# PSUM bank choice for the routing counts in the tail of the attention phase, where the last output projection and the expert phase overlap

A Trainium2 kernel in raw Bass, reviewed for correctness before it was run.

## The reference

~~~python
import numpy as np
import jax
import jax.numpy as jnp
def _softmax(x, axis=-1):
    return jax.nn.softmax(x, axis=axis)
def _gelu(x):
    return jax.nn.gelu(x, approximate=True)
def _silu(x):
    return jax.nn.silu(x)
def _sigmoid(x):
    return jax.nn.sigmoid(x)
def _layernorm(x, axis=-1, eps=1e-05):
    m = jnp.mean(x, axis=axis, keepdims=True)
    v = jnp.var(x, axis=axis, keepdims=True)
    return (x - m) / jnp.sqrt(v + eps)
def _scatter_add(tgt, idx, src, axis=0):
    return tgt.at[idx].add(src)
def _segment_sum(src, seg, n):
    return jax.ops.segment_sum(src, seg, n)
kernel_name = 'mk_hybrid_d1_jaxref_r8_787530'
def setup_inputs(seed: int=0):
    np.random.seed(seed)
    _w = jnp.asarray
    def _L0_attn_a_setup():
        import jax, jax.numpy as jnp
        import numpy as np
        HEADS = 16
        DIM_HEAD = 64
        key = jax.random.key(seed)
        k1, k2, k3, k4 = jax.random.split(key, 4)
        B, T, D = (4, 128, 128)
        x = jax.random.normal(k1, (B, T, D), dtype=jnp.float32)
        w_qkv = jax.random.normal(k2, (3 * HEADS * DIM_HEAD, D), dtype=jnp.float32) * (1.0 / np.sqrt(D))
        w_out = jax.random.normal(k3, (D, HEADS * DIM_HEAD), dtype=jnp.float32) * (1.0 / np.sqrt(HEADS * DIM_HEAD))
        rel_bias = jax.random.normal(k4, (2 * 128 - 1, HEADS), dtype=jnp.float32) * 0.02
        return {'x': x, 'w_qkv': w_qkv, 'w_out': w_out, 'rel_bias': rel_bias}
    _L0_attn_a_in = _L0_attn_a_setup()
    def _L0_attn_b_setup():
        import jax, jax.numpy as jnp
        import numpy as np
        B, T, C = (64, 32, 128)
        N_HEAD, HEAD_SIZE, KV_RANK = (16, 64, 128)
        BLOCK_SIZE = 32
        key = jax.random.key(seed)
        ks = jax.random.split(key, 5)
        HD = N_HEAD * HEAD_SIZE
        def init(k, shape):
            fan_in = shape[0]
            bound = 1.0 / np.sqrt(fan_in)
            return jax.random.uniform(k, shape, jnp.float32, -bound, bound)
        return {'x': jax.random.normal(ks[0], (B, T, C), jnp.float32), 'w_kv_down': init(ks[1], (C, KV_RANK)), 'w_kv_up': init(ks[2], (KV_RANK, 2 * HD)), 'w_q': init(ks[3], (C, HD)), 'w_out': init(ks[4], (HD, C))}
    _L0_attn_b_in = _L0_attn_b_setup()
    def _L0_ffn_setup():
        import jax, jax.numpy as jnp
        import numpy as np
        B, S, D, F, E = (4, 256, 128, 512, 8)
        LN_EPS = 1e-05
        key = jax.random.key(seed)
        ks = jax.random.split(key, 6)
        sc = 0.02
        return {'x': jax.random.normal(ks[0], (B, S, D), dtype=jnp.float32), 'Wr': jax.random.normal(ks[1], (D, E), dtype=jnp.float32) * sc, 'br': jnp.zeros((E,), jnp.float32), 'ln_g': jnp.ones((D,), jnp.float32), 'ln_b': jnp.zeros((D,), jnp.float32), 'W1': jax.random.normal(ks[2], (E, D, F), dtype=jnp.float32) * sc, 'b1': jnp.zeros((E, F), jnp.float32), 'W2': jax.random.normal(ks[3], (E, F, D), dtype=jnp.float32) * sc, 'b2': jnp.zeros((E, D), jnp.float32)}
    _L0_ffn_in = _L0_ffn_setup()
    _d = {'L0_attn_a_x': _L0_attn_a_in['x'], 'L0_attn_a_w_qkv': _L0_attn_a_in['w_qkv'], 'L0_attn_a_w_out': _L0_attn_a_in['w_out'], 'L0_attn_a_rel_bias': _L0_attn_a_in['rel_bias'], 'L0_attn_b_w_kv_down': _L0_attn_b_in['w_kv_down'], 'L0_attn_b_w_kv_up': _L0_attn_b_in['w_kv_up'], 'L0_attn_b_w_q': _L0_attn_b_in['w_q'], 'L0_attn_b_w_out': _L0_attn_b_in['w_out'], 'L0_ffn_Wr': _L0_ffn_in['Wr'], 'L0_ffn_br': _L0_ffn_in['br'], 'L0_ffn_ln_g': _L0_ffn_in['ln_g'], 'L0_ffn_ln_b': _L0_ffn_in['ln_b'], 'L0_ffn_W1': _L0_ffn_in['W1'], 'L0_ffn_b1': _L0_ffn_in['b1'], 'L0_ffn_W2': _L0_ffn_in['W2'], 'L0_ffn_b2': _L0_ffn_in['b2']}
    _x0 = _d['L0_attn_a_x']
    _d['L0_attn_a_x'] = jax.random.normal(jax.random.fold_in(jax.random.key(seed), 1), (8, 256, 128), dtype=_x0.dtype)
    del _x0
    return _d
def reference(L0_attn_a_x, L0_attn_a_w_qkv, L0_attn_a_w_out, L0_attn_a_rel_bias, L0_attn_b_w_kv_down, L0_attn_b_w_kv_up, L0_attn_b_w_q, L0_attn_b_w_out, L0_ffn_Wr, L0_ffn_br, L0_ffn_ln_g, L0_ffn_ln_b, L0_ffn_W1, L0_ffn_b1, L0_ffn_W2, L0_ffn_b2):
    def _L0_attn_a_ref(x, w_qkv, w_out, rel_bias):
        import jax, jax.numpy as jnp
        import numpy as np
        HEADS = 16
        DIM_HEAD = 64
        b, t, _ = x.shape
        h, dh = (HEADS, DIM_HEAD)
        scale = dh ** (-0.5)
        qkv = x @ w_qkv.T
        qkv = qkv.reshape(b, t, dh, 3, h).transpose(3, 0, 4, 1, 2)
        q, k, v = (qkv[0], qkv[1], qkv[2])
        scores = jnp.einsum('bhid,bhjd->bhij', q, k) * scale
        rel = jnp.arange(t)[None, :] - jnp.arange(t)[:, None] + (t - 1)
        bias = rel_bias[rel]
        scores = scores + bias.transpose(2, 0, 1)[None]
        attn = jax.nn.softmax(scores, axis=-1)
        out = jnp.einsum('bhij,bhjd->bhid', attn, v)
        out = out.transpose(0, 2, 1, 3).reshape(b, t, h * dh)
        return out @ w_out.T
    def _L0_attn_b_ref(x, w_kv_down, w_kv_up, w_q, w_out):
        import jax, jax.numpy as jnp
        import numpy as np
        B, T, C = (64, 32, 128)
        N_HEAD, HEAD_SIZE, KV_RANK = (16, 64, 128)
        BLOCK_SIZE = 32
        Bx, Tx, Cx = x.shape
        HD = N_HEAD * HEAD_SIZE
        latent_kv = x @ w_kv_down
        kv = latent_kv @ w_kv_up
        k, v = (kv[..., :HD], kv[..., HD:])
        k = k.reshape(Bx, Tx, N_HEAD, HEAD_SIZE)
        v = v.reshape(Bx, Tx, N_HEAD, HEAD_SIZE)
        q = (x @ w_q).reshape(Bx, Tx, N_HEAD, HEAD_SIZE)
        scale = HEAD_SIZE ** (-0.5)
        att = jnp.einsum('bqhd,bkhd->bhqk', q, k) * scale
        causal = jnp.tril(jnp.ones((Tx, Tx), dtype=bool))
        att = jnp.where(causal, att, -jnp.inf)
        att = jax.nn.softmax(att, axis=-1)
        y = jnp.einsum('bhqk,bkhd->bqhd', att, v)
        y = y.reshape(Bx, Tx, HD)
        return y @ w_out
    def _L0_ffn_ref(x, Wr, br, ln_g, ln_b, W1, b1, W2, b2):
        import jax, jax.numpy as jnp
        import numpy as np
        B, S, D, F, E = (4, 256, 128, 512, 8)
        LN_EPS = 1e-05
        tokens_shape = x.shape[:-1]
        xt = x.reshape(-1, x.shape[-1])
        router_logits = xt @ Wr + br
        router_probs = jax.nn.softmax(router_logits, axis=-1)
        gates = jnp.max(router_probs, axis=-1, keepdims=True)
        idx = jnp.argmax(router_probs, axis=-1)
        onehot = jax.nn.one_hot(idx, E, dtype=xt.dtype)
        mu = jnp.mean(xt, axis=-1, keepdims=True)
        var = jnp.mean(jnp.square(xt - mu), axis=-1, keepdims=True)
        xn = (xt - mu) * jax.lax.rsqrt(var + LN_EPS) * ln_g + ln_b
        h = jnp.einsum('te,td,edf->tf', onehot, xn, W1) + b1[idx]
        h = jax.nn.relu(h)
        y = jnp.einsum('te,tf,efd->td', onehot, h, W2) + b2[idx]
        y = y * gates
        return y.reshape(tokens_shape + (y.shape[-1],))
    x = L0_attn_a_x
    x = x + _L0_attn_a_ref(_layernorm(x, axis=-1), L0_attn_a_w_qkv, L0_attn_a_w_out, L0_attn_a_rel_bias)
    x = x + _L0_ffn_ref(_layernorm(x, axis=-1), L0_ffn_Wr, L0_ffn_br, L0_ffn_ln_g, L0_ffn_ln_b, L0_ffn_W1, L0_ffn_b1, L0_ffn_W2, L0_ffn_b2)
    x = x + _L0_attn_b_ref(_layernorm(x, axis=-1), L0_attn_b_w_kv_down, L0_attn_b_w_kv_up, L0_attn_b_w_q, L0_attn_b_w_out)
    x = x + _L0_ffn_ref(_layernorm(x, axis=-1), L0_ffn_Wr, L0_ffn_br, L0_ffn_ln_g, L0_ffn_ln_b, L0_ffn_W1, L0_ffn_b1, L0_ffn_W2, L0_ffn_b2)
    return x
_drawn_inputs = setup_inputs
def setup_inputs(seed=0):
    import zlib
    import numpy as np
    out = dict(_drawn_inputs(seed))
    spreads = {'L0_ffn_br': (0.0, 0.1),
     'L0_ffn_ln_g': (1.0, 0.6),
     'L0_ffn_ln_b': (0.0, 2.0),
     'L0_ffn_b1': (0.0, 0.725),
     'L0_ffn_b2': (0.0, 0.1)}
    factors = {'L0_attn_a_rel_bias': 29.236, 'L0_attn_b_w_q': 8.0}
    for name, (base, spread) in spreads.items():
        noise = np.random.default_rng([zlib.crc32(name.encode()), seed]).standard_normal(out[name].shape)
        drawn = base * np.exp(spread * noise) if base else spread * noise
        out[name] = jnp.asarray(drawn.astype(out[name].dtype))
    for name, factor in factors.items():
        out[name] = (out[name] * factor).astype(out[name].dtype)
    return out
~~~

## The kernel before

This version deadlocked:

~~~text
DeadlockException: Deadlock detected!
simulate(): machine quiescent with 11 timeline(s) still parked — deadlock:
  core 0 I-10498: parked on SemWait { wait: SyncWait { sync_type: semaphore, id: 163, ant_name: Some("t_cnt"), wait_mode: sem_ge_imm, wait_value: Some(4), wait_reg: None }, receive_overhead_ns: 4 }
  core 0 I-13471: parked on SemWait { wait: SyncWait { sync_type: semaphore, id: 179, ant_name: Some("a_cnt"), wait_mode: sem_ge_imm, wait_value: Some(4), wait_reg: None }, receive_overhead_ns: 7 }
  core 0 I-13473: parked on DeviceAcquire { device: Engine { engine: DVE, component: WAIT_STAGE }, role: OTHER, parts: DeviceParts { mask: 65535, mode: 0 } }
  core 0 I-13474: parked on DeviceAcquire { device: Engine { engine: DVE, component: WAIT_STAGE }, role: OTHER, parts: DeviceParts { mask: 65535, mode: 0 } }
  core 0 I-13476: parked on DeviceAcquire { device: Engine { engine: DVE, component: WAIT_STAGE }, role: OTHER, parts: DeviceParts { mask: 65535, mode: 0 } }
  core 0 I-13478: parked on DeviceAcquire { device: Engine { engine: DVE, component: WAIT_STAGE }, role: OTHER, parts: DeviceParts { mask: 65535, mode: 0 } }
  core 0 I-13480: parked on DeviceAcquire { device: Engine { engine: DVE, component: WAIT_STAGE }, role: OTHER, parts: DeviceParts { mask: 65535, mode: 0 } }
  core 0 I-16073: parked on SemWait { wait: SyncWait { sync_type: semaphore, id: 157, ant_name: Some("t_pv"), wait_mode: sem_ge_imm, wait_value: Some(64), wait_reg: None }, receive_overhead_ns: 0 }
[cut]
~~~

Parts that the change does not touch are left out, as marked.

~~~python
from contextlib import ExitStack
import numpy as np
import concourse.bass as bass
from concourse import mybir
F32 = mybir.dt.float32
F32R = mybir.dt.float32r
I32 = mybir.dt.int32
U32 = mybir.dt.uint32
ALU = mybir.AluOpType
ACT = mybir.ActivationFunctionType
AX = mybir.AxisListType.X
NT = 16
NB = 8
NE = 8
NU = 8 * NB
CH = ((0, 12), (12, 16))
REGS = tuple(128 * (b - a) + 128 for a, b in CH)
XROWS = tuple(NE * r + 7 * 128 for r in REGS)
NS = tuple(b - a + 7 for a, b in CH)
F_OF = (0, NS[0])
NF = sum(NS)
GROUPS = [(4 * g, min(4 * g + 4, NS[0])) for g in range(5)] + [(NS[0] + 4 * g, min(NS[0] + 4 * g + 4, NF)) for g in range(3)]
NG = len(GROUPS)
FIRST_OF = {a: g for g, (a, b) in enumerate(GROUPS)}
GROUP_OF = {n: g for g, (a, b) in enumerate(GROUPS) for n in range(a, b)}
BACK = ((0, 4), (4, 8), (8, 12), (12, 14), (14, 16))
BACK_OF = {j: g for g, (a, b) in enumerate(BACK) for j in range(a, b)}
NOWHERE = 1 << 20
EPS = 1e-5
BIG = 3.0e38
MASKED = 1.0e30
ROUTED = {1: (0, 4), 3: (4, 8), 5: (8, 12), 6: (12, 14), 7: (14, 16)}
ROUTE_NO = {b: r for r, b in enumerate(ROUTED)}
NR = len(ROUTED)
VALUES = {0: (0, 0), 1: (0, 1), 2: (0, 2), 4: (0, 3)}
for _b in range(1, NB):
    VALUES |= {8 * _b + 2 * _n - 2: (_b, _n) for _n in range(4)}
VALUE_NO = {v: i for i, v in enumerate(VALUES[s] for s in sorted(VALUES))}
NY = 8
NX = 24
BLOCKS = [[(k, min(16, r // 128 - k)) for k in range(0, r // 128, 16)] for r in XROWS]
FILLS = [16 * len(b) for b in BLOCKS]
D_W = 5 + 2 * NE
LAST = {NU + 1: (0, 1, 2, 3), NU + 2: (4, 5), NU + 4: (6, 7)}
LAST_KEEP = NU + 3
F0 = NU + 1
OFF = F0 + NF
STEPS = F0 + NF + 3
PRE = {"a": -7, "a2": -5, "b": -4, "c": -3}
PRE_0 = {"a": -6, "a2": -4, "b": -3, "c": -2}
LAST_POST = {"sums": 68, "a": 69, "b": 70, "c": 70, "lg": 71, "d": 71, "place": 72}
POST = {"a": 14, "b": 15, "c": 16, "lg": 16, "d": 18, "place": 18}
GATES = (15, 25)
INDEX = {60: (0, 0), 62: (0, 1), 73: (1, 0), 74: (1, 1), 75: (1, 2)}
WE = 512 + 128 + 4
def at(s, lag):
    b, c = divmod(s - lag, 8)
    return b if c == 0 and 0 <= b < NB else None
def pre_at(s, part, st):
    if s == PRE_0[part]:
# ... lines 61 to 63 left out
def post_at(s, part):
    if s == LAST_POST[part]:
        return NB - 1
    b = at(s, POST[part])
    return b if b is not None and b < NB - 1 else None
def nrm1_by_dve(u):
    return u > NU - 4
def build(nc, t):
    pe, dve, act, pool, sp = nc.tensor, nc.vector, nc.scalar, nc.gpsimd, nc.sync
    ctx = ExitStack()
    def sem(name):
        return ctx.enter_context(nc.semaphore(name))
    def sb(name, shape, dt=F32, scope=None):
        return (scope or ctx).enter_context(nc.sbuf_tensor(name, shape, dt))
    ps = [ctx.enter_context(nc.psum_tensor(f"ps{i}", [128, 512], F32)) for i in range(8)]
    PT_ = ps[0]
    PS = [(ps[1], ps[2]), (ps[3], ps[7])]
    PP = ps[4:6]
    PO = ps[6]
    xs_dram = [[nc.dram_tensor(f"xs_scratch{st}{c}", (XROWS[c], 129), F32).ap() for c in range(2)] for st in range(2)]
    ys_dram = [nc.dram_tensor(f"ys_scratch{st}", (NT * 128, 128), F32).ap() for st in range(2)]
# ... lines 85 to 92 left out
    bas, hot = sb("bas", [128, 4, NE]), sb("hot", [128, 4, NE])
    gmx, cnt = sb("gmx", [128, 4]), sb("cnt", [128, 64])
    padt = sb("padt", [128, 129])
    wqkh, wqkl = sb("wqkh", [128, 2048], F32R), sb("wqkl", [128, 2048], F32R)
# ... lines 97 to 161 left out
    TA, = at_first(first, sb("T", [128, 16 * 256 + 128], scope=first))
# ... lines 163 to 181 left out
    a_x, a_l, a_vs, a_t, a_ex, a_pt0 = (sem(n) for n in ("a_x", "a_l", "a_vs", "a_t", "a_ex", "a_pt0"))
    a_o, a_oTs, a_pTs, a_cnt, a_kd = (sem(n) for n in ("a_o", "a_oTs", "a_pTs", "a_cnt", "a_kd"))
    a_fx, a_fr, a_ge = (sem(n) for n in ("a_fx", "a_fr", "a_ge"))
    v_c = sem("v_c")
# ... lines 186 to 218 left out
    def pool_steps(st):
        U0, B0 = NU * st, NB * st
        to_send = []
        def send():
            j, r, b = to_send.pop(0)
            c = b >= NB - 2
            pool.wait_ge(d_empty[st][c], FILLS[c])
            pool.wait_ge(v_pos, NR * st + r + 1)
# ... lines 227 to 230 left out
        def weigh(u):
            U = U0 + u
# ... lines 233 to 246 left out
        def step(s):
# ... lines 248 to 250 left out
            if (b := pre_at(s - 1, "a", st)) is not None:
                pool_pow(rstd, half[:, 0:2], v_var0, p_pow0, B0 + b + 1)
            if (b := at(s, 13)) is not None and b < NB - 1:
                pool_pow(r2, half[:, 0:4], v_var1, p_pow1, B0 + b + 1)
            if s == LAST_POST["sums"]:
                pool_pow(r2, half[:, 0:4], v_var1, p_pow1, B0 + NB)
            if (b := post_at(s, "a")) is not None:
                pool.wait_ge(v_xn, B0 + b + 1)
# ... lines 259 to 268 left out
            if (b := post_at(s, "place")) is not None and b in ROUTED:
                to_send.extend((j, ROUTE_NO[b], b) for j in range(*ROUTED[b]))
                while to_send and b >= NB - 2:
                    send()
            if 0 <= n - 2 < NF:
# ... lines 274 to 284 left out
        setup(pool.memset(padt[:, 0:128], 0.0))
        k["padt"] = setup(pool.memset(padt[:, 128:129].bitcast(I32), NOWHERE))
        setup(pool.iota(xn[:, :, 128:129].bitcast(I32).rearrange("p t a -> p (t a)"), pattern=[[128, NT]], base=0,
                        channel_multiplier=1))
        setup(pool.memset(b_cm[:, :], 0.0))
        k["cm"] = setup(pool.affine_select(out=b_cm[:, :], in_=b_cm[:, :], compare_op=ALU.is_ge, fill=MASKED,
                                           base=128, pattern=[[-1, 256]], channel_multiplier=1))
    def pool_program():
        steps = [pool_steps(st) for st in range(2)]
        pool_pow(rstd, half[:, 0:2], v_var0, p_pow0, 1)
        constants()
        for s in range(OFF + STEPS):
            if s < STEPS:
                steps[0](s)
            if s >= OFF + min(PRE_0.values()):
                steps[1](s - OFF)
    turn, held = [], {0: None, 1: (v_m, 2), 2: (v_m, 3), 3: (v_m, 4), 7: None}
    def claim(bank, done, n):
        if held[bank]:
            pe.wait_ge(*held[bank])
        held[bank] = (done, n)
        return ps[bank]
    def spare(use, done, n, bank=None):
        if bank is None:
            bank = turn.pop(0)
            turn.append(bank)
        bank_of[use] = bank
        return claim(bank, done, n)
    def three(out, ah, al, bh, bl, first=True, last=True):
        pe.matmul(out, ah, bh, start=first, stop=False)
        pe.matmul(out, al, bh, start=False, stop=False)
        return pe.matmul(out, ah, bl, start=False, stop=last)
    def tr(out, src):
        return pe.transpose(out, src, ident[:, :])
    def pe_weights(n):
        g, j = divmod(n, 2)
        for c in range(4):
            i = tr(ps[n][:, 128 * c:128 * c + 128], (wqn, wkn)[j][:, 4 * g + c, :])
        i.then_inc(t_m, 1)
    def h_bank(n):
        return ps[1 + n % 2] if n < 20 else ps[4 + n % 2]
    def y_bank(n):
        if n < 3:
            return ps[5]
        if n % 2 == 0 or n == NF - 1:
            return ps[6]
        return ps[5] if n < 18 else ps[0]
    def pe_steps(st):
        experts = [None] * 4
        causal = st == 1
        U0, B0 = NU * st, NB * st
        kH, kL = (a_lth, a_ltl) if st else (a_xth, a_xtl)
        def pre_b(b):
            PX = spare(("x", B0 + b), v_x, B0 + b + 1, None if B0 + b else 7)
            pe.wait_ge(v_xh, B0 + b + 1)
            for j in range(2):
                i = tr(PX[:, 128 * j:128 * j + 128], a_xh[:, j, :])
            i.then_inc(t_x, 1)
        def pre_c(b):
            PX = spare(("l", b), v_l, b + 1)
            pe.wait_ge(a_x, B0 + b + 1)
            pe.wait_ge(v_x, B0 + b + 1)
            if b == 0:
                pe.wait_ge(a_kd, 1)
                pe.wait_ge(v_kd, 1)
            three(PX[:, 0:256], kdh[:, :], kdl[:, :], a_xth[b % 2][:, :], a_xtl[b % 2][:, :]).then_inc(t_lat, 1)
        def key_ready(b):
            if st:
                pe.wait_ge(a_l, b + 1)
                pe.wait_ge(v_l, b + 1)
            else:
                pe.wait_ge(a_x, b + 1)
                pe.wait_ge(v_x, b + 1)
        def values(b, n):
            k = 4 * B0 + VALUE_NO[(b, n)] + 1
            j, half_ = n // 2, n % 2
            PX = spare(("v", st, b, n), a_vs, k)
            key_ready(b)
            if b == 0:
                pe.wait_ge(a_wv, 3 if st else 2)
                pe.wait_ge(v_wv, 3 if st else 2)
            r = slice(512 * half_, 512 * half_ + 512)
            c = slice(128 * j, 128 * j + 128)
            three(PX[:, :], kH[b % 2][:, c], kL[b % 2][:, c], wvh[:, r], wvl[:, r]).then_inc(t_v, 1)
        def QK(u):
            b, c = divmod(u, 8)
            if c == 0:
                pe.wait_ge(a_x, B0 + b + 1)
                pe.wait_ge(v_x, B0 + b + 1)
                key_ready(b)
            if u in ((0, 4), (0,))[st]:
                n = (2 + u // 2, 6)[st]
                pe.wait_ge(a_m, n)
                pe.wait_ge(v_m, n)
            if U0 + u:
                pe.wait_ge(a_t, U0 + u)
            if U0 and u == 0:
                pe.wait_ge(v_wv, 3)
                pe.wait_ge(v_wo, 3)
                pe.wait_ge(v_res, NB)
                pe.wait_ge(v_fy, NF - 2)
            r, r2_ = slice(128 * c, 128 * c + 128), slice(1024 + 128 * c, 1024 + 128 * c + 128)
            three(PT_[:, 0:256], wqkh[:, r], wqkl[:, r], a_xth[b % 2][:, :], a_xtl[b % 2][:, :])
            three(PT_[:, 256:512], wqkh[:, r2_], wqkl[:, r2_], kH[b % 2][:, :], kL[b % 2][:, :]).then_inc(t_t, 1)
        def S(u):
            qk = a_qk[(U0 + u) % 2]
            pe.wait_ge(a_t, U0 + u + 1)
            for hh, bank in enumerate(((1, 2), (3, 7))[u % 2]):
                claim(bank, v_mn, 2 * (U0 + u) + hh + 1)
            for it in range(2):
                w = 128 if causal and it == 0 else 256
                for hh in range(2):
                    rows = slice(64 * hh, 64 * hh + 64)
                    i = pe.matmul(PS[u % 2][hh][:, 256 * it:256 * it + w], qk[rows, 128 * it:128 * it + 128],
                                  qk[rows, 256:256 + w], start=True, stop=True)
            i.then_inc(t_s, 1)
        def TR(u):
            ring = a_ring[(U0 + u) % 4]
            pe.wait_ge(p_nrm, U0 + u + 1)
            if nrm1_by_dve(u):
                pe.wait_ge(v_nrm, 3 * st + u - (NU - 4))
            for hh in range(2):
                bank = PP[hh]
                if U0 + u:
                    pe.wait_ge(v_pt1 if hh else a_pt0, U0 + u)
                for jt in range(2):
                    for it in range(2):
                        if causal and jt > it:
                            continue
                        i = tr(bank[:, 256 * jt + 128 * it:256 * jt + 128 * it + 128],
                               ring[:, hh, it, 128 * jt:128 * jt + 128])
                i.then_inc(t_tr, 1)
        def PV(u):
            b, c = divmod(u, 8)
            pe.wait_ge(a_pt0, U0 + u + 1)
            pe.wait_ge(v_pt1, U0 + u + 1)
            if U0 and u == 0:
                pe.wait_ge(v_fy, NF)
            if c == 0:
                pe.wait_ge(a_vs, 4 * B0 + VALUE_NO[(b, 3)] + 1)
            if U0 + u and u % 2 == 0:
                pe.wait_ge(v_o, (U0 + u) // 2)
            col = 256 * (u % 2)
            for jt in range(2):
                lo = 128 if causal and jt == 1 else 0
                for hh in range(2):
                    i = pe.matmul(PO[64 * hh:64 * hh + 64, col + lo:col + 256],
                                  a_v[b % 2][:, jt, 128 * c + 64 * hh:128 * c + 64 * hh + 64],
                                  a_pt[(U0 + u) % 2][:, hh, 256 * jt + lo:256 * jt + 256], start=(jt == 0), stop=(jt == 1))
            i.then_inc(t_pv, 1)
        def out_weights(b):
            if b == 0:
                pe.wait_ge(a_wo, 3 if st else 2)
                pe.wait_ge(v_wo, 3 if st else 2)
        def out(b):
            PX = spare(("o", B0 + b), a_oTs, 7 * st + b + 1)
            pe.wait_ge(a_o, (U0 + 8 * b + 8) // 2)
            pe.wait_ge(v_o, (U0 + 8 * b + 8) // 2)
            out_weights(b)
            for c in range(8):
                i = three(PX[:, 0:256], wo[:, c, 0:128], wo[:, c, 128:256], a_oh[:, c, :], a_ol[:, c, :],
                          first=(c == 0), last=(c == 7))
            i.then_inc(t_out, 1)
        def out_2(b):
            PX = spare(("o2", B0 + b), v_res, NB * st + b + 1)
            pe.wait_ge(a_oTs, 7 * st + b + 1)
            for j in range(2):
                i = tr(PX[:, 128 * j:128 * j + 128], a_oT[:, 128 * j:128 * j + 128])
            i.then_inc(t_o2, 1)
        def out_last(*cs):
            b = NB - 1
            if cs[0] == 0:
                spare(("o", B0 + b), v_res, B0 + NB, 7)
            for c in cs:
                pe.wait_ge(a_o, (U0 + 8 * b + c + 2) // 2)
                pe.wait_ge(v_o, (U0 + 8 * b + c + 2) // 2)
                for j, bank in enumerate((ps[7], PT_)):
                    r = slice(128 * j, 128 * j + 128)
                    pe.matmul(bank[:, 0:256], a_oh[:, c, r], wo[:, c, :], start=(c == 0), stop=False)
                    i = pe.matmul(bank[:, 0:128], a_ol[:, c, r], wo[:, c, 0:128], start=False, stop=(c == 7))
            if cs[-1] == 7:
                i.then_inc(t_last, 1)
        def post_b(b):
            PX = spare(("p", B0 + b), a_pTs, B0 + b + 1)
            pe.wait_ge(v_ph, B0 + b + 1)
            for j in range(2):
                i = tr(PX[:, 128 * j:128 * j + 128], a_ph[:, j, :])
            i.then_inc(t_pp, 1)
        def post_c(b):
            PX = spare(("lg", B0 + b), v_lg, B0 + b + 1)
            pe.wait_ge(a_pTs, B0 + b + 1)
            if st == 0 and b == 0:
                pe.wait_ge(d_wr, 16)
            for j in range(2):
                i = pe.matmul(PX[:, 8 * j:8 * j + 8], a_pT[:, 128 * j:128 * j + 128], wr[:, :], start=True, stop=True)
            i.then_inc(t_lg, 1)
        def post_d(b):
            t0, t1 = ROUTED[b]
            n8 = 8 * (t1 - t0)
            r = NR * st + ROUTE_NO[b]
            PX = spare(("cnt", r), a_cnt, r + 1)
            pe.wait_ge(v_hot, r + 1)
            if r == 0:
                pe.wait_ge(p_set, k["tri"])
            h = hot[:, 0:t1 - t0, :].rearrange("p t e -> p (t e)")
            pe.matmul(PX[:, 0:n8], tri[:, :], h, start=True, stop=True)
            pe.matmul(PX[:, n8:2 * n8], ones[:, :], h, start=True, stop=True).then_inc(t_cnt, 1)
        def extra(s):
            for g in range(2 if s == 4 else 0):
                if g == 0:
                    pe.wait_ge(d_won, 16)
                bank = spare(("wo", g), v_wo, g + 1)
                for j in range(4):
                    i = tr(bank[:, 128 * j:128 * j + 128], won[:, 512 * g + 128 * j:512 * g + 128 * j + 128])
                i.then_inc(t_wo, 1)
        def XT(g):
            a0, a1 = GROUPS[g]
            bank = spare(("xt", st, g), a_fx, NG * st + g + 1, 3)
            pe.wait_ge(d_xs[g], 16 * (a1 - a0) * (st + 1))
            for n in range(a0, a1):
                i = tr(bank[:, 128 * (n - a0):128 * (n - a0) + 128], f_xs[:, n % NX, 0:128])
            i.then_inc(t_fx, 1)
        def H(n):
            g = GROUP_OF[n]
            j = n - GROUPS[g][0]
            if j == 0:
                pe.wait_ge(a_fx, NG * st + g + 1)
            pe.wait_ge(v_fw, NF * st + n + 1)
            if n < 20:
                claim(1 + n % 2, a_fr, NF * st + n + 1)
            else:
                pe.wait_ge(a_fr, NF * st + n - 1)
            for f in range(4):
                r = slice(128 * f, 128 * f + 128)
                i = pe.matmul(h_bank(n)[:, r], f_w1[n % 4][:, r], f_xt[g % 2][:, 128 * j:128 * j + 128],
                              start=True, stop=True)
            i.then_inc(t_fh, 1)
        def Y(n):
            if n in FIRST_OF:
                experts[0:4] = load(mybir.EngineType.PE, f_ei, *GROUPS[FIRST_OF[n]], NE - 1)
            e = experts[n - GROUPS[GROUP_OF[n]][0]]
            pe.wait_ge(a_fr, NF * st + n + 1)
            if n:
                pe.wait_ge(v_fy, NF * st + (n if y_bank(n) is y_bank(n - 1) else n - 1))
            for f in range(4):
                i = pe.matmul(y_bank(n)[:, 0:128], f_ht[n % 3][:, 128 * f:128 * f + 128],
                              w2[:, bass.ds(e * 4 + f, 1), :].rearrange("p a n -> p (a n)"),
                              start=(f == 0), stop=(f == 3))
            i.then_inc(t_fy, 1)
        def begin():
            pe.wait_ge(p_set, k_id)
            pe.wait_ge(d_wqk[0], 64)
            for n in range(2):
                pe_weights(n)
            pre_b(0)
            pe.wait_ge(d_wqk[1], 64)
            pe_weights(2)
            pe.wait_ge(v_x, 1)
            pe_weights(3)
            pe.wait_ge(d_wv, 32)
            for g in range(2):
                for j in range(4):
                    i = tr(ps[4 + g][:, 128 * j:128 * j + 128], wvn[:, 4 * g + j, :])
                i.then_inc(t_wv, 1)
        def step(s):
            n = s - F0
            turn[:] = (7, 3) if s < 0 or s >= NU else (3, 7, 1, 2) if s % 2 else (1, 2, 3, 7)
            if 0 <= s < NU:
                QK(s)
            if s in VALUES:
                values(*VALUES[s])
            if (b := pre_at(s, "b", st)) is not None:
                pre_b(b)
            if st and (b := pre_at(s, "c", st)) is not None:
                pre_c(b)
            if (b := at(s, 13)) is not None and b < NB - 1:
                out_2(b)
            if s < NU:
                after(s)
            if 4 <= s < NU + 4:
                TR(s - 4)
            if 0 <= n < NF:
                H(n)
            if (b := at(s, 12)) is not None and b < NB - 1:
                out(b)
            if s % 2 and 1 <= s < NU:
                S(s - 1)
                S(s)
            if s % 2 and 5 <= s < NU + 4:
                PV(s - 5)
                PV(s - 4)
            if s in LAST:
                out_last(*LAST[s])
            if s == LAST_POST["b"]:
                post_b(NB - 1)
            if 2 <= n < NF + 2:
                Y(n - 2)
            for g in range(NG):
                if n == max(GROUPS[g][0] - 2, -1):
                    XT(g)
            if s >= NU:
                after(s)
        def after(s):
            if (b := post_at(s, "b")) is not None and b < NB - 1:
                post_b(b)
            if (b := post_at(s, "c")) is not None:
                post_c(b)
            if (b := post_at(s, "d")) is not None and b in ROUTED:
                post_d(b)
            if st == 0:
                extra(s)
        return begin, step
    def pe_program():
        begin, steps = zip(*(pe_steps(st) for st in range(2)))
        begin[0]()
        for s in range(OFF + STEPS):
            if s < STEPS:
                steps[0](s)
            if s >= OFF + min(PRE_0.values()):
                steps[1](s - OFF)
    def act_high(high, src, done, scale=None):
        act.activation(high, src, ACT.Copy, scale=1.0 if scale is None else scale).then_inc(done, 1)
    def w_part(w, n):
        g, j = divmod(n, 2)
        return w[:, 1024 * j + 512 * g:1024 * j + 512 * g + 512]
    def w_scale(n):
        return None if n % 2 else -0.125
    def act_steps(st):
        causal = st == 1
        U0, B0 = NU * st, NB * st
        def inputs_free(b):
            g = B0 + b - 2
            if g >= 0:
                act.wait_ge(t_t, 8 * g + 8)
                act.wait_ge(t_v, 4 * (g // NB * NB) + VALUE_NO[(g % NB, 3)] + 1)
        def pre_b(b):
            act.wait_ge(t_x, B0 + b + 1)
            inputs_free(b)
            if st and b >= 2:
                act.wait_ge(t_lat, b - 1)
            act_high(a_xth[b % 2][:, :], ps[bank_of[("x", B0 + b)]][:, 0:256], a_x)
        def pre_c(b):
            act.wait_ge(t_lat, b + 1)
            inputs_free(b)
            act_high(a_lth[b % 2][:, :], ps[bank_of[("l", b)]][:, 0:256], a_l)
        def keep(u):
            b, c = divmod(u, 8)
            act.wait_ge(t_pv, U0 + u + 2)
            if c == 0 and b:
                act.wait_ge(t_out, 7 * st + b)
            elif c == 0 and st:
                act.wait_ge(t_last, 1)
            act_high(a_oh[:, c:c + 2, :].rearrange("p c n -> p (c n)"), PO[:, :], a_o)
        def T(u):
            act.wait_ge(t_t, U0 + u + 1)
            if U0 + u >= 2:
                act.wait_ge(t_s, U0 + u - 1)
            act.copy(a_qk[(U0 + u) % 2][:, :], PT_[:, :]).then_inc(a_t, 1)
        def values(b, n):
            j, half_ = n // 2, n % 2
            r = slice(512 * half_, 512 * half_ + 512)
            act.wait_ge(t_v, 4 * B0 + VALUE_NO[(b, n)] + 1)
            if B0 + b >= 2:
                act.wait_ge(t_pv, U0 + 8 * (b - 2) + 8)
            act.copy(a_v[b % 2][:, j, r], ps[bank_of[("v", st, b, n)]][:, :]).then_inc(a_vs, 1)
        def TR(u):
            act.wait_ge(t_tr, 2 * (U0 + u) + 1)
            pt = a_pt[(U0 + u) % 2]
            if U0 + u >= 2:
                act.wait_ge(t_pv, U0 + u - 1)
            if causal:
                act.copy(pt[:, 0, 0:256], PP[0][:, 0:256])
                i = act.copy(pt[:, 0, 384:512], PP[0][:, 384:512])
            else:
                i = act.copy(pt[:, 0, :], PP[0][:, :])
            i.then_inc(a_pt0, 1)
        def expo(u, heads=(0, 1)):
            U = U0 + u
            ring, mn, sm = a_ring[U % 4], a_mn[U % 4], a_sm[U % 4]
            for hh in heads:
                act.wait_ge(v_mn, 2 * (U0 + u) + hh + 1)
                if U >= 4 and hh == 0:
                    act.wait_ge(v_rs, U0 + u - 3)
                for it in range(2):
                    w = 128 if causal and it == 0 else 256
                    q = slice(2 * hh + it, 2 * hh + it + 1)
                    i = act.activation(ring[:, hh, it, 0:w], ring[:, hh, it, 0:w], ACT.Exp,
                                       bias=mn[:, q], scale=-1.0, accum_out=sm[:, q])
            if 1 in heads:
                i.then_inc(a_ex, 1)
        def out(b):
            act.wait_ge(t_out, 7 * st + b + 1)
            if 7 * st + b:
                act.wait_ge(t_o2, 7 * st + b)
            act.copy(a_oT[:, :], ps[bank_of[("o", B0 + b)]][:, 0:256]).then_inc(a_oTs, 1)
        def post_b(b):
            act.wait_ge(t_pp, B0 + b + 1)
            if B0 + b:
                act.wait_ge(t_lg, B0 + b)
            act.copy(a_pT[:, :], ps[bank_of[("p", B0 + b)]][:, 0:256]).then_inc(a_pTs, 1)
        def post_d(b):
# ... lines 686 to 688 left out
            if r:
                act.wait_ge(v_used, r)
            act.copy(cnt[:, 0:2 * n8], ps[bank_of[("cnt", r)]][:, 0:2 * n8]).then_inc(a_cnt, 1)
        def extra(s):
            for g in range(2 if s == 4 else 0):
# ... lines 694 to 715 left out
        def next_weights(n):
# ... lines 717 to 723 left out
            if n == 15:
                act.wait_ge(t_v, 4 * NB)
                act_high(wvh[:, :], bu[:, 1024:2048], a_wv)
            if n == 17:
# ... lines 728 to 744 left out
        def step(s):
# ... lines 746 to 768 left out
            if 2 <= s <= NU:
                expo(s - 2, (0, 1) if s % 2 or s == NU else (0,))
            if (b := at(s, 12)) is not None and b < NB - 1:
                out(b)
            if 0 <= n < NF:
# ... lines 774 to 846 left out
    def place(t0, t1, r):
        n = t1 - t0
        c = cnt[:, 0:16 * n].rearrange("p (a t e) -> p a t e", a=2, e=NE)
        V(dve.tensor_copy(bas[:, 0, :], run[:, :]))
        dve.wait_ge(a_cnt, r + 1)
        for j in range(1, n):
            V(dve.tensor_tensor(bas[:, j, :], c[:, 1, j - 1, :], bas[:, j - 1, :], ALU.add))
# ... lines 854 to 872 left out
    def dve_steps(st):
        experts = [None] * 4
        causal = st == 1
        U0, B0 = NU * st, NB * st
        def pre_a(b):
            if st == 0:
# ... lines 879 to 896 left out
        def S(u):
            c = u % 8
            U = U0 + u
# ... lines 900 to 923 left out
        def weigh(u):
            U = U0 + u
# ... lines 926 to 948 left out
        def out_last():
            b = NB - 1
            xx = x[:, 2 * b:2 * b + 2, :]
            dve.wait_ge(t_last, st + 1)
# ... lines 953 to 1071 left out
        def step(s):
# ... lines 1073 to 1083 left out
            if st and (b := pre_at(s, "c", st)) is not None:
                pre_c(b)
            if (b := at(s, 13)) is not None and b < NB - 1:
                out_2(b)
            if st == 0:
# ... lines 1089 to 1095 left out
            if s % 2 and 3 <= s < NU:
                weigh(s - 3)
            if (b := at(s, 13)) is not None and b < NB - 1:
                sums(b)
            if (b := pre_at(s, "a2", st)) is not None:
# ... lines 1101 to 1231 left out
_INS = ["L0_attn_a_x", "L0_attn_a_w_qkv", "L0_attn_a_w_out", "L0_attn_b_w_kv_down", "L0_attn_b_w_kv_up",
        "L0_attn_b_w_q", "L0_attn_b_w_out", "L0_ffn_Wr", "L0_ffn_br", "L0_ffn_ln_g", "L0_ffn_ln_b",
        "L0_ffn_W1", "L0_ffn_b1", "L0_ffn_W2", "L0_ffn_b2"]
_SHORT = {"L0_attn_a_x": "x", "L0_attn_a_w_qkv": "w_qkv", "L0_attn_a_w_out": "w_out_a",
# ... lines 1236 to 1238 left out
def kernel(**inputs):
# ... lines 1240 to 1243 left out
    def give(name, a):
        arrays[f"in_{name}"] = a
        t[name] = nc.dram_tensor(f"in_{name}", a.shape, mybir.dt.from_np(a.dtype), kind="ExternalInput").ap()
# ... lines 1247 to 1252 left out
    t["out"] = nc.dram_tensor("out_0", (8, 256, 128), F32, kind="ExternalOutput").ap()
# ... lines 1254 to 1257 left out
~~~

## The change

The tail of each stage splits the last block's output projection over three steps, keeping its sums in `ps[7]` and `PT_` until the residual add has read them. The routing count matmul of block 6 falls inside that window, so it is now given bank 3 by name instead of the next bank in rotation. Bank 3 otherwise carries the expert input transposes at that time, and the `held` table orders the two uses. All other count matmuls keep the rotation.

~~~diff
--- before.py
+++ after.py
@@ -481,9 +481,9 @@
         def post_d(b):
             t0, t1 = ROUTED[b]
             n8 = 8 * (t1 - t0)
             r = NR * st + ROUTE_NO[b]
-            PX = spare(("cnt", r), a_cnt, r + 1)
+            PX = spare(("cnt", r), a_cnt, r + 1, 3 if b == NB - 2 else None)
             pe.wait_ge(v_hot, r + 1)
             if r == 0:
                 pe.wait_ge(p_set, k["tri"])
             h = hot[:, 0:t1 - t0, :].rearrange("p t e -> p (t e)")
~~~

## The check

The check is the build for the chip, then a run in the instruction-level simulator with its race detector on. The run must end, and the outputs must be finite and agree with the reference within bounds. The ways it can end:

A. it passes
B. a data race: two accesses to the same memory (SBUF, PSUM or DRAM) that nothing orders, a PSUM bank conflict among them
C. a semaphore race: a wait that different increments can meet, or an increment or clear that is not ordered with a wait and can change what the wait sees
D. deadlock or hang: instructions wait on each other for ever, whether the build finds the cycle, the simulator stops, or the run times out
E. NaN or inf turns up in an output or on the way
F. wrong values: finite, but they differ from the reference by more than the check allows
G. a read of memory that was never written or still holds another tile's data, or an access out of bounds
H. the build refuses the kernel: no space, an operand or instruction that the hardware rules do not allow, or a check of the builder such as low-precision accumulation
I. the chip stops the program with an error

## The review, before the run

**What the old version waited for.** `post_at(s, "d")` gives block 6 at s = 18 + 48 = 66. For s >= NU, `turn` is reset to `(7, 3)`, so the old `spare` took bank 7. At s = 65, `out_last(0, 1, 2, 3)` had set `held[7] = (v_res, B0 + 8)`. The DVE raises that `v_res` only after `t_last`, which the PE sends at s = 68. The PE thus waited on its own later work. ACT at `t_cnt >= 4` and DVE at `a_cnt >= 4` in the log fit r = 3, the same block. The remaining parked wait, `t_pv >= 64`, needs PV(63) at s = 67, so it fits as a consequence.

**Bank 3 before the new use.** S(63) claims it at s = 63. XT(0) claims it at s = 64 (n = -1) and leaves `held[3] = (a_fx, 8*st + 1)`. The new claim at s = 66 waits for that value. H(0) at s = 65 already waited for the same `a_fx`, so this wait adds no edge.

**Bank 3 after it.** `held[3]` becomes `(a_cnt, r + 1)`. XT(1) runs at n = 2, s = 67, and waits for it. ACT's `post_d` raises `a_cnt` after `t_cnt`, and the log shows ACT already standing there. Its `v_used >= 3` belongs to the earlier `place` with r = 2. No cycle appears. ACT finds the bank through `bank_of[("cnt", r)]`, which `spare` still sets for a named bank.

**Bank 7 between s = 65 and `v_res`.** Other spares in that window:
- `post_c(6)` is at s = 64, before the claim; `out_last` waits for its `v_lg`.
- `out_2` ends at s = 61 and VALUES ends at s = 60.
- XT always names bank 3.
- `post_b(7)` at s = 70 takes bank 7 and waits for `v_res`, after `t_last` at s = 68.

No claimant is left inside the window.

**Later rotation.** At s = 70 `post_b(7)` takes 7 and `post_c(7)` takes 3, waiting for `a_fx` of XT(1). XT(2) at s = 71 waits for `v_lg` 8. `post_d(7)` at s = 71 takes 7 and waits for `a_pTs` 8. `b == NB - 2` excludes block 7, so its bank is unchanged.

**PT_ during the split projection.** S(63) waited for `a_t` 64 before `out_last` writes `PT_`. Y(19) is the next writer, at s = 86, after the PE passed `v_res` at s = 70. Stage 1's QK(0) also waits for `v_res`.

**Accumulation.** `start=(c == 0)` clears each bank once. No other matmul now enters `ps[7]` or `PT_` between the chunks. Columns 128:256 never get `stop=True`. The Trainium skill's PSUM page says that flag has no effect on the sums.

**a_oh.** `out_last` waits on both `a_o` and `v_o` with (56 + c + 2) // 2, giving 29, 29, 30, 30, 31, 31, 32, 32. These match one `keep` per pair. The next stage's first `keep` waits for `t_last`.

**Stage 1.** r = 8 and `a_fx` 9 follow the same order. Its first steps begin at absolute step 89, far from stage 0's step 66.

**Shapes.** n8 = 16, so columns 0:32 of a 512-column bank are written. Both matmuls have `start=True`, and ACT copies exactly that range. No value changes, only the bank.

**Least trust.** Everything after s = 66 was not reached by the old run, and several DVE and ACT step bodies are not shown. The tightest place is s = 70: `post_b(NB - 1)` comes before Y(3) on the PE and waits for `v_ph` 8. If the DVE reads Y(3) before it makes that value, the two block each other. A one-step-later DVE read, which the PE order suggests, avoids this. H(21) reusing `ps[5]` after Y(17) also rests on hidden DVE order through `v_fw`.

Chances: A 0.66, B 0.08, C 0.02, D 0.13, E 0.02, F 0.05, G 0.02, H 0.01, I 0.01.

Forecast: A

## The result

The version passed the check. It also gave the right result on a Trainium2 chip.

## Why

**What the earlier run decides.** The two versions differ in one argument. The old one deadlocked and the new one passed, so the bank choice is the cause.

The order on the PE queue, by count, is as follows. At s = 65 `out_last(0, 1, 2, 3)` runs `spare(("o", B0 + b), v_res, B0 + NB, 7)`, which leaves `held[7] = (v_res, 8)` in stage 0. At s = 66 comes `out_last(4, 5)`, and then `post_d(6)` in `after`, since 18 + 8 * 6 = 66. At s = 68 comes `out_last(6, 7)`, which sends `t_last`.

For s >= NU the rotation is `(7, 3)`, and `post_d(6)` was its first taker in that step, so it drew bank 7. The waiter, `post_d(6)`, stood before the holder's end, `out_last(6, 7)`, on the same queue. The DVE's `out_last` begins with `dve.wait_ge(t_last, st + 1)`, so `v_res` 8 could not come. The parked waits `t_cnt` 4 and `a_cnt` 4 match r = 3, which is block 6. The PE's own line is not among the eight printed.

**Bank 3 before the count.** XT(0) at s = 64 leaves `held[3] = (a_fx, 1)`. H(0) at s = 65 already waits for that value, so the new claim stalls on nothing new.

**Bank 3 after the count.** This is the new edge on this bank. XT(1) at s = 67 now waits for `a_cnt` 4 instead of `a_fx` 1. It would block only if ACT, itself or through another engine, needed work from the PE at or behind XT(1) before its `post_d` could finish. The old run shows the `t_cnt` 4 wait already reached while the PE stood at s = 66. ACT's further wait is `v_used` 3. The DVE stood at `a_cnt` 4, inside `place` with r = 3, so the `place` with r = 2 was behind it.

**Bank 7 during the split projection.** After `post_c(6)` at s = 64, the next claimants are `out_last` at s = 65 and `post_b(7)` at s = 70. The latter follows `t_last`, so its wait for `v_res` can end. Nothing else writes `ps[7]` while its sum is open.

**Slips that would break it (not run).**
- Dropping the `held[7]` wait to cure the hang would put a `start=True` matmul into the open sum. By the Trainium skill's PSUM page, such a matmul clears the written-bits of the whole bank on the quadrants it writes. The second count matmul clears the bits of columns 0:16 again and sets those of 16:32. The later `start=False` projection matmuls would then overwrite what stands in the other columns and add onto the counts in columns 16:32.
- Naming bank 0 would hit the other half of the same sum, `PT_`. There `held[0]` is `None` until its first claim, so in stage 0 no wait would be placed at all.
- Naming bank 4, 5 or 6 would fail while the program is built, because `held` has no such key.

**Stage 1.** The same order holds with r = 8 and `a_fx` 9. The passing run covers both stages.

**Not settled.** The DVE and ACT step bodies are largely left out, so the order at s = 70, where `post_b(7)` waits for `v_ph` 8 ahead of Y(3), is shown not to block by the run and not by a printed line. How much the new edge costs in time is not shown.

## On a chip

The Trainium skill's PSUM page says the chip does not arbitrate two engines on one bank and quadrant, but raises an error and may return wrong data. Here the chip run gave the right result, which is evidence for its timing and not a proof of order for every timing.

## The review in hindsight

The review was right. The deciding step was to follow the new claim forwards as well as backwards: "`held[3]` becomes `(a_cnt, r + 1)`. XT(1) runs at n = 2, s = 67, and waits for it." It then used the old log to show that the reader, ACT, already stood at the matching wait, and traced ACT's `v_used` wait to an earlier `place`, so no cycle through the new edge appeared. Listing every claimant of bank 7 from s = 64 to s = 70 closed the question whether a second taker remained.

One small flaw: it speaks of "The remaining parked wait", as if the log were whole. The log names 11 parked timelines, prints eight and is then cut, and the PE's own wait is not among them. That the PE waited for `v_res` comes from counting steps in the code, and the log only agrees with it.

Its doubt about s = 70 was fair with the DVE body left out, and the run closed it.

## What to carry to other kernels

When a rotating bank allocator meets a use that stays open over several steps, list every claim made between its first and last instruction on the same queue. A claim there that draws the held bank makes the engine wait for its own later work. When a use is moved to another bank, check the edges on both banks: what the new claim waits for, which later claim now waits for it, and what the next claim of the old bank now waits for. A log from the deadlocked run helps, since it shows how far the other engines had come.
